# A change to a kernel

A Trainium2 kernel in raw Bass. Each change is traced through the code before it is run; then its result is given, and at the end why.

## The inputs

From the reference program:

~~~python
kernel_name = 'mk_sandwich_d1_jaxref_r4_b4fd83'
~~~

The reference program's inputs, by name, type and shape:

~~~text
L0_attn_x: float32 [2, 2048, 256]
L0_attn_Wq: float32 [256, 256]
L0_attn_Wk: float32 [256, 256]
L0_attn_Wv: float32 [256, 256]
L0_attn_Wo: float32 [256, 256]
L0_ffn_W_r: float32 [256, 256]
L0_ffn_W_k: float32 [256, 256]
L0_ffn_W_v: float32 [256, 256]
L0_ffn_mu_r: float32 [256]
L0_ffn_mu_k: float32 [256]
~~~

## The kernel

This version passes the check below. Parts that the changes do not touch are left out, as marked.

~~~python
from contextlib import ExitStack
from math import factorial
import concourse.bass as bass
from concourse import mybir
P = 128
F32 = mybir.dt.float32
BF16 = mybir.dt.bfloat16
ACT = mybir.ActivationFunctionType
ALU = mybir.AluOpType
AX_X = mybir.AxisListType.X
B, T, D, H = 2, 2048, 256, 16
DH = D // H
HEADS = B * H
BLOCKS = B * T // P
KB = T // P
CB = 4
BC = KB // CB
CHUNKS = B * BC
CT = CB * P
KT = D // P
PARTS = 3
PAIRS = ((0, 0), (0, 1), (0, 2), (1, 0), (1, 1), (2, 0))
ROWS = len(PAIRS) * DH
GROUP = 4
NG = T // GROUP
VW = 32
QC = T // CT
EPS = 1e-6
LN_EPS = 1e-5
SHIFT = 65.0
SINH_TERMS = 14
SR = (DH - 1) * H // 2
LOADS = PARTS
G_FIRST, G_STEPS = 2, 11
X1_POOL = 2
OUT_POOL = 6
OUT_ROOT = 9
NORM_STEPS = {(n // 4, n % 4): (BC + c, part) for n, (c, part) in enumerate((
    (0, "stats"), (1, "stats"), (0, 0), (0, 1), (2, "stats"), (1, 0), (1, 1), (3, "stats"), (2, 0), (2, 1),
    (3, 0), (3, 1)))}
GROUPS_AT = {(BC + 1 + j // 6, j % 6): (j,) for j in range(KB)}
def sandwich(nc, x, wq, wk, wv, wo, wr, wkf, wvf, mus, ident, headsum, sign, diag, out):
    with ExitStack() as ctx:
        def sb(name, shape, dt=F32):
            return ctx.enter_context(nc.sbuf_tensor(name, shape, dt))
        def sem(name):
            return ctx.enter_context(nc.semaphore(name))
        q_parts = nc.dram_tensor("q_parts", (PARTS, B, DH, H, T), BF16, kind="Internal").ap()
        k_parts = nc.dram_tensor("k_parts", (PARTS, B, DH, H, T), BF16, kind="Internal").ap()
        w_sb = {n: sb(f"w_{n}", [P, KT, 2 * SR if n in "qk" else D]) for n in ("q", "k", "v", "o", "r", "kf", "vf")}
        ident_sb = sb("ident_sb", [P, P])
        headsum_sb = sb("headsum_sb", [SR, 2, VW])
        sign_sb = sb("sign_sb", [2 * VW, 1])
        diag_sb = sb("diag_sb", [KB, KB])
        mu_sb = sb("mu_sb", [P, 2, KT])
        omu_sb = sb("omu_sb", [P, 2, KT])
        one_eps = sb("one_eps", [P, 1])
        ln_eps = sb("ln_eps", [P, 1])
        eps_col = sb("eps_col", [P, 1])
        one_col = sb("one_col", [P, 1])
        zero_col = sb("zero_col", [P, KT])
        x_sb = sb("x_sb", [P, BLOCKS, D])
        y_sb = sb("y_sb", [P, BLOCKS, D])
        v_sb = sb("v_sb", [P, BLOCKS, D])
        by_head = "p (g k i) -> p g k i"
        v_heads = v_sb[:, :, :].rearrange("p a b -> p (a b)").rearrange(by_head, g=HEADS, k=KB)
        o_heads = y_sb[:, :, :].rearrange("p a b -> p (a b)").rearrange(by_head, g=HEADS, k=KB)
        work = sb("work", [P, 4 * T])
        clipped, rest = (work[:, n * T:(n + 1) * T].rearrange("p (t n) -> p t n", t=4) for n in range(2))
        root, dim0 = (work[0:2 * VW, (4 + n) * T // 2:(5 + n) * T // 2].rearrange("p (b n) -> p b n", b=2)
                      for n in range(2))
        parts0 = work[0:2 * VW, 3 * T:3 * T + PARTS * CT].bitcast(BF16).rearrange("p (b s n) -> p b s n", b=2, s=PARTS)
        probs = work[:, :].rearrange("p (n q) -> p n q", n=4)
        xT = work[:, 0:2 * KT * (CT + 1)].rearrange("p (b k t) -> p b k t", b=2, k=KT)
        mixed = work[:, T + 16:3 * T + 16].rearrange("p (b w k t) -> p b w k t", b=2, w=2, k=KT)
        mix_prev = v_sb[:, :, :].rearrange("p a b -> p (a b)")[:, 0:4 * KT * CT].rearrange(
            "p (b w k t) -> p b w k t", b=2, w=2, k=KT)
        token = sb("token", [P, 2, CB, D])
        vT = sb("vT", [P, 2, KT, CT])
        square = sb("square", [P, 4, CT])
        unread = sb("unread", [P, 2, D])
        parts = sb("parts", [P, 4, PARTS, CT], BF16)
        qT = sb("qT", [P, 2, T], BF16)
# ... lines 84 to 92 left out
        sc = {n: sb(f"sc_{n}", [P, BLOCKS]) for n in
              ("sd", "rstd", "ss", "y0", "z", "zm", "t", "u", "w", "d", "d0", "inn", "f", "a", "dn", "mean", "var", "m2", "lo", "hi", "shift", "scale")}
        ps = ctx.enter_context(nc.psum_tensor("ps", [P, 8, CT], F32))
        s_const = sem("s_const")
# ... lines 97 to 115 left out
        s_scores, s_exp, s_pv, s_oT, s_otr, s_rden, s_out = map(
            sem, ("s_scores", "s_exp", "s_pv", "s_oT", "s_otr", "s_rden", "s_out"))
        e_token, e_tr, e_trc, e_wo, e_woc, e_ss = map(sem, ("e_token", "e_tr", "e_trc", "e_wo", "e_woc", "e_ss"))
        e_bn0, e_clip, e_bn, e_norm, e_x1, e_bn1 = map(sem, ("e_bn0", "e_clip", "e_bn", "e_norm", "e_x1", "e_bn1"))
        f_token, f_tr, f_xT, f_prev, f_mix, f_k, f_relu, f_sq = map(
            sem, ("f_token", "f_tr", "f_xT", "f_prev", "f_mix", "f_k", "f_relu", "f_sq"))
        f_r, f_sig, f_kv, f_o, f_bn, f_norm = map(sem, ("f_r", "f_sig", "f_kv", "f_o", "f_bn", "f_norm"))
        f_out_pool, f_out = map(sem, ("f_out_pool", "f_out"))
        s_done = sem("s_done")
        N_CONST = 5 + len(w_sb)
        x_blocks = x.rearrange("(n p) d -> p n d", p=P)
        out_blocks = out.rearrange("(n p) d -> p n d", p=P)
        def blocks(t, first, n=1):
            return t[:, bass.ds(first, n), :].rearrange("p n d -> p (n d)")
        def after(eng, semaphore, value):
            if not isinstance(value, int) or value > 0:
                eng.wait_ge(semaphore, value)
        block = ctx.enter_context(nc.Block())
        @block.sync
        def _(sp):
# ... lines 136 to 143 left out
            def store0(c):
                b, cc = c // BC, c % BC
                sp.wait_ge(s_z0, c + 1)
                sp.wait_ge(s_z1, c + 1)
                sp.wait_ge(s_z2, c + 1)
                for n, dst in enumerate((q_parts, k_parts)):
                    sp.dma_start(dst[:, b, 0, :, cc * CT:(cc + 1) * CT].rearrange("s h t -> h s t"),
                                 parts0[n * VW:n * VW + H, c % 2, :, :]).then_inc(s_store0[c % 2], 16)
            def load_head(b, h, buf):
                runs = [(p, PARTS - p, PAIRS.index((p, 0)) * DH) for p in range(PARTS)]
                for p, n, row in runs:
                    sp.dma_start(kT[row:row + n * DH, buf, :],
                                 k_parts[0:n, b, :, bass.ds(h, 1), :].rearrange("s i h t -> s i (h t)")
                                 ).then_inc(s_k[buf], 16)
                for p, n, row in runs:
                    sp.dma_start(qT[row:row + n * DH, buf, :],
                                 q_parts[p:p + 1, b, :, bass.ds(h, 1), :].rearrange("s i h t -> s i (h t)")
                                 .broadcast_to([n, DH, T])).then_inc(s_q[buf], 16)
            def batch_stored(b):
                for t in range(4):
                    sp.wait_ge(s_store[t], 16 * (BC * (b + 1) + (b == 0 and t < 2)))
                for n in range(2):
                    sp.wait_ge(s_store0[n], 32 * BC // 2 * (b + 1))
# ... lines 167 to 189 left out
            for c in range(CHUNKS):
                if c < OUT_POOL:
                    sp.wait_ge(f_out_pool, c + 1)
                else:
                    sp.wait_ge(f_out, c - OUT_POOL + 1)
                sp.dma_start(out_blocks[:, c * CB:(c + 1) * CB, :],
# ... lines 196 to 198 left out
        def _(pool):
            nc.gpsimd.memset(one_eps[:, :], 1.0 + EPS).then_inc(s_memset, 1)
            nc.gpsimd.memset(ln_eps[:, :], LN_EPS).then_inc(s_memset, 1)
            nc.gpsimd.memset(eps_col[:, :], EPS).then_inc(s_memset, 1)
            nc.gpsimd.memset(one_col[:, :], 1.0).then_inc(s_memset, 1)
# ... lines 204 to 209 left out
            def second_rest(c):
                pool.wait_ge(s_z0, c + 1)
                nc.gpsimd.tensor_tensor(dim0[:, c % 2, :], dim0[:, c % 2, :], parts0[:, c % 2, 0, :],
                                        ALU.subtract).then_inc(s_zrest, 1)
            def load_v(g, buf):
                v = v_heads[:, bass.ds(g, 1), :, :].rearrange("p g k i -> p (g k) i")
                nc.gpsimd.tensor_tensor(v_head[:, buf, :, 0:DH], v, one_col[:, :].unsqueeze(2).broadcast_to([P, KB, DH]),
                                        ALU.mult).then_inc(s_vhead, 1)
# ... lines 218 to 230 left out
            pool.wait_ge(s_vcopy, 2 * CHUNKS)
            with pool.Fori(1, HEADS // 2) as i:
                for buf in range(2):
                    pool.wait_ge(s_pv, i * (2 * KB) + (buf - 1) * KB)
                    load_v(i * 2 + buf, buf)
            def gather(c, first=0, heads=H):
                b, cc = c // BC, c % BC
                for j in range(CB):
                    last = nc.gpsimd.tensor_tensor(
                        token[:, c % 2, j, first * DH:(first + heads) * DH].rearrange("p (h i) -> p h i", h=heads),
                        o_heads[:, b * H + first:b * H + first + heads, cc * CB + j, :],
                        one_col[:, :].unsqueeze(2).broadcast_to([P, heads, DH]), ALU.mult)
                return last
            pool.wait_ge(s_out, H)
            for c in range(BC):
                after(pool, e_tr, c - 1)
                gather(c).then_inc(e_token, 1)
            pool.wait_ge(s_out, HEADS - 1)
            for c in range(BC, BC + 2):
                pool.wait_ge(e_tr, c - 1)
                gather(c, 0, H - 1)
            pool.wait_ge(s_out, HEADS)
            for c in range(BC, BC + 2):
                gather(c, H - 1, 1).then_inc(e_token, 1)
            for c in range(BC + 2, CHUNKS):
                pool.wait_ge(e_tr, c - 1)
                gather(c).then_inc(e_token, 1)
            def residual(c):
                pool.wait_ge(e_norm, c + 1)
                nc.gpsimd.tensor_tensor(blocks(x_sb, c * CB, CB), blocks(x_sb, c * CB, CB),
                                        blocks(v_sb, c * CB, CB), ALU.add).then_inc(e_x1, 1)
# ... lines 262 to 269 left out
        def _(act):
            act.wait_ge(s_memset, 8)
            def row_norms(src, done, c, first=0):
                for j in range(CB):
                    blk = c * CB + j
                    after(act, done, blk - first - 1)
                    nc.scalar.activation(unread[:, blk % 2, 1:D], src[:, blk, 1:D], ACT.Square,
                                         accum_out=sc["ss"][:, blk:blk + 1]).then_inc(done, 1)
            asked = [0]
            def answer(dst, src, func, b, bias=None, own=None, n=KB):
                if own:
                    act.wait_ge(*own)
                else:
                    asked[0] += 1
                    act.wait_ge(s_ask, asked[0])
                nc.scalar.activation(sc[dst][:, b * n:(b + 1) * n], sc[src][:, b * n:(b + 1) * n], func,
                                     **({} if bias is None else {"bias": bias[:, 0:1]})).then_inc(s_answer, 1)
            def norm_sd(c):
                act.wait_ge(s_var, c + 1)
                nc.scalar.activation(sc["sd"][:, c * CB:(c + 1) * CB], sc["var"][:, c * CB:(c + 1) * CB], ACT.Sqrt,
                                     bias=ln_eps[:, 0:1]).then_inc(s_sd, 1)
            def norm_squares(c):
                act.wait_ge(s_clip, c + 1)
                row_norms(y_sb, s_ss, c)
            def log_map(b, stage):
                if stage == 0:
                    answer("y0", "ss", ACT.Sqrt, b, one_eps, own=(s_ss, (b + 1) * KB))
                if stage == 1:
                    answer("u", "t", ACT.Sqrt, b)
                    answer("dn", "inn", ACT.Sqrt, b)
                if stage == 2:
                    answer("d", "w", ACT.Ln, b)
            norm_sd(0)
            for c in range(BC):
# ... lines 304 to 309 left out
            def make_square(c, t):
                act.wait_ge(s_clipped, c * 4 + t + 1)
                after(act, s_norms, c)
                nc.scalar.activation(square[0:SR, t, :], clipped[0:SR, t, :], ACT.Square).then_inc(s_square, 1)
            def part0(c, t):
                after(act, s_store[t], 16 * c)
                nc.scalar.activation(parts[0:SR, t, 0, :], clipped[0:SR, t, :], ACT.Copy).then_inc(s_p0, 1)
            def v_copy(c, n):
                b, cc = c // BC, c % BC
                act.wait_ge(s_vps, c * 2 + n + 1)
                for j in range(2):
                    last = nc.scalar.activation(v_heads[:, b * H:(b + 1) * H, cc * CB + n * 2 + j, :],
                                                ps[:, 6 + n, j * D:(j + 1) * D].rearrange("p (h i) -> p h i", h=H),
                                                ACT.Copy)
                last.then_inc(s_vcopy, 1)
            def make_root(c):
                act.wait_ge(s_norms, c + 1)
                after(act, s_dim0, c - 1)
                nc.scalar.activation(root[:, c % 2, :], ps[0:2 * VW, 2, :], ACT.Sqrt,
                                     bias=one_eps[0:2 * VW, 0:1]).then_inc(s_root, 1)
            def part00(c):
                act.wait_ge(s_dim0, c + 1)
                after(act, s_store0[c % 2], 32 * (c // 2))
                nc.scalar.activation(parts0[:, c % 2, 0, :], dim0[:, c % 2, :], ACT.Copy).then_inc(s_z0, 1)
# ... lines 334 to 372 left out
            def exp_map(b):
                answer("u", "ss", ACT.Sqrt, b, eps_col, own=(e_ss, KB) if b == 1 else None)
            def exps(g, first, last=False):
                for kb in range(KB):
                    if last and kb == OUT_ROOT:
                        exp_map(0)
                    if first and kb == 0:
                        act.wait_ge(s_rest, 4 * CHUNKS)
                        act.wait_ge(s_square, 4 * CHUNKS)
                    if first and kb == 1:
                        act.wait_ge(s_p2, 4 * CHUNKS)
                    if first and kb == 2:
                        act.wait_ge(s_z2, CHUNKS)
                    if first and kb == 3:
                        for n in range(2):
                            act.wait_ge(s_store0[n], 32 * CHUNKS // 2)
                    for half in range(2):
                        act.wait_ge(s_scores, g * (2 * KB) + (kb * 2 + half + 1))
                        if not first or kb >= 4:
                            act.wait_ge(s_pv, g * KB + (kb - 3))
                        nc.scalar.activation(
                            probs[:, kb % 4, half * 2 * CT:(half + 1) * 2 * CT].rearrange("p (a q) -> p a q", a=2),
                            ps[:, half * 2:half * 2 + 2, :], ACT.Exp, scale=DH ** -0.5).then_inc(s_exp, 1)
            exps(0, True)
            with act.Fori(0, HEADS // 2 - 1) as i:
                exps(i * 2 + 1, False)
                exps(i * 2 + 2, False)
            exps(HEADS - 1, False, True)
            def out_vT(c):
                act.wait_ge(e_tr, c + 1)
                after(act, e_wo, 2 * (c - 1))
                nc.scalar.activation(vT[:, c % 2, :, :], ps[:, 4:6, :], ACT.Copy).then_inc(e_trc, 1)
            def out(c):
                if c + 1 < CHUNKS:
                    out_vT(c + 1)
                for n in range(2):
                    act.wait_ge(e_wo, c * 2 + n + 1)
                    nc.scalar.activation(blocks(v_sb, c * CB + n * 2, 2), ps[:, 6 + n, :], ACT.Copy).then_inc(e_woc, 1)
                act.wait_ge(e_woc, c * 2 + 2)
                row_norms(v_sb, e_ss, c, KB)
            def out_norm(b):
                answer("y0", "inn", ACT.Sqrt, b, one_eps)
                answer("sd", "var", ACT.Sqrt, b, ln_eps)
            def token_norm(b, n=KB):
                answer("sd", "var", ACT.Sqrt, b, ln_eps, n=n)
            def to_xT(c):
                par = c % 2
                act.wait_ge(f_tr, c + 1)
                after(act, f_mix, 2 * (c - 1))
                if c:
                    act.wait_ge(f_xT, 2 * c)
                nc.scalar.activation(xT[:, par, :, 0], zero_col[:, :] if c % BC == 0 else xT[:, 1 - par, :, CT],
                                     ACT.Copy).then_inc(f_xT, 1)
                nc.scalar.activation(xT[:, par, :, 1:CT + 1], ps[:, 4:6, :], ACT.Copy).then_inc(f_xT, 1)
                act.wait_ge(f_xT, 2 * c + 2)
                for w in range(2):
                    for k in range(KT):
                        last = nc.scalar.activation(mix_prev[:, par, w, k, :], xT[:, par, k, 0:CT], ACT.Copy,
                                                    scale=omu_sb[:, w, k:k + 1])
                    last.then_inc(f_prev, 1)
            def relu_squares(c):
                after(act, f_sq, c * KT)
                for dt in range(KT):
                    act.wait_ge(f_k, c * KT + dt + 1)
                    nc.scalar.activation(square[:, dt, :], ps[:, 2 + dt, :], ACT.Relu).then_inc(f_relu, 1)
                after(act, f_kv, c * 2)
                for dt in range(KT):
                    act.wait_ge(f_relu, c * KT + dt + 1)
                    nc.scalar.activation(square[:, 2 + dt, :], square[:, dt, :], ACT.Square).then_inc(f_sq, 1)
            def gate(c):
                act.wait_ge(f_r, c + 1)
                after(act, f_o, c - 1)
                nc.scalar.activation(vT[:, c % 2, :, :], ps[:, 0:2, :], ACT.Sigmoid).then_inc(f_sig, 1)
            out_norm(0)
            out_vT(BC)
            out(BC)
            out(BC + 1)
            out(BC + 2)
            token_norm(0)
            out(BC + 3)
            to_xT(0)
            exp_map(1)
            for c in range(CHUNKS):
                if c + 1 < CHUNKS and c not in (2, 3, 4):
                    to_xT(c + 1)
                relu_squares(c)
                if c == 5:
                    token_norm(0)
                gate(c)
                if c == 1:
                    to_xT(3)
                    out_norm(1)
                if c == 2:
                    token_norm(2, 2 * CB)
                if c == 3:
                    to_xT(4)
                    token_norm(3, 2 * CB)
                if c == 4:
                    to_xT(5)
                if c == BC + 2:
                    token_norm(2, 2 * CB)
                if c == BC + 3:
                    token_norm(CHUNKS - 2, CB)
            token_norm(CHUNKS - 1, CB)
        @block.vector
        def _(dve):
            links = [0]
            def link(ins):
                links[0] += 1
                ins.then_inc(s_link, 1)
                dve.wait_ge(s_link, links[0])
            def small(name, b, n=KB):
                return sc[name][:, b * n:(b + 1) * n]
            def layer_stats(src, done, c, first=0):
                for j in range(CB):
                    last = nc.vector.bn_stats(stats[:, c * CB + j, :], src[:, c * CB + j, first:D])
                last.then_inc(done, 1)
            def statistic(n, b, size):
                return stats[:, b * size:(b + 1) * size, n:n + 1].rearrange("p n o -> p (n o)")
            def combine_stats(b, size=KB):
                even, odd, m2_even, m2_odd = (statistic(n, b, size) for n in (1, 4, 2, 5))
                a, w, z, mean = (small(n, b, size) for n in ("a", "w", "z", "mean"))
                nc.vector.tensor_tensor(a, even, odd, ALU.subtract)
                nc.vector.tensor_tensor(w, m2_even, m2_odd, ALU.add)
                link(nc.vector.tensor_tensor(z, even, odd, ALU.add))
                nc.vector.tensor_scalar(mean, z, 0.5, None, ALU.mult)
                link(nc.vector.scalar_tensor_tensor(a, a, 0.25, a, ALU.mult, ALU.mult))
                return nc.vector.scalar_tensor_tensor(small("var", b, size), w, 1.0 / D, a, ALU.mult, ALU.add)
            answers = [0]
            def ask(ins):
                ins.then_inc(s_ask, 1)
            def wait_answer():
                answers[0] += 1
                dve.wait_ge(s_answer, answers[0])
            dve.wait_ge(s_memset, 8)
            def norm_stats(c):
                dve.wait_ge(s_x[c], 16)
                layer_stats(x_sb, s_bn, c)
                dve.wait_ge(s_bn, c + 1)
                combine_stats(c, CB).then_inc(s_var, 1)
            def norm(c, half=None):
                if half != 1:
                    dve.wait_ge(s_sd, c + 1)
                    link(nc.vector.reciprocal(small("rstd", c, CB), small("sd", c, CB)))
                for j in range(0 if half != 1 else CB // 2, CB if half != 0 else CB // 2):
                    blk = c * CB + j
                    last = nc.vector.tensor_scalar(y_sb[:, blk, :], x_sb[:, blk, :], sc["mean"][:, blk:blk + 1],
# ... lines 520 to 526 left out
            def log_map(b, stage):
# ... lines 528 to 540 left out
                wait_answer()
                link(nc.vector.tensor_scalar(s["z"], s["y0"], 1.0 + EPS, None, ALU.max))
                link(nc.vector.tensor_scalar(s["dn"], s["z"], -1.0, None, ALU.add))
                ask(nc.vector.scalar_tensor_tensor(s["t"], s["z"], 1.0, s["dn"], ALU.add, ALU.mult))
                link(nc.vector.tensor_tensor(s["d0"], s["y0"], s["z"], ALU.subtract))
                link(nc.vector.tensor_tensor(s["a"], s["d0"], s["d0"], ALU.mult))
                link(nc.vector.tensor_tensor(s["inn"], s["ss"], s["a"], ALU.subtract))
                ask(nc.vector.tensor_scalar(s["inn"], s["inn"], EPS, None, ALU.max))
            norm_stats(0)
            for c in range(BC):
# ... lines 551 to 557 left out
            def to_token(c):
                after(dve, s_tr, c - 1)
                for j in range(CB):
                    blk = c * CB + j
                    last = nc.vector.tensor_scalar(token[:, c % 2, j, :], y_sb[:, blk, :],
                                                   sc["f"][:, blk:blk + 1], None, ALU.mult)
                last.then_inc(s_token, 1)
            def clip(c, t):
                dve.wait_ge(s_proj, c * 4 + t + 1)
                after(dve, s_rest, (c - 1) * 4 + t + 1)
                after(dve, s_square, (c - 1) * 4 + t + 1)
                nc.vector.tensor_scalar(clipped[0:SR, t, :], ps[0:SR, t % 2, :], -5.0, 5.0,
                                        ALU.max, ALU.min).then_inc(s_clipped, 1)
            def later_parts(c, t):
                dve.wait_ge(s_rest, c * 4 + t + 1)
                nc.vector.tensor_copy(parts[0:SR, t, 1, :], rest[0:SR, t, :]).then_inc(s_p1, 1)
                dve.wait_ge(s_p1, c * 4 + t + 1)
                nc.vector.tensor_tensor(parts[0:SR, t, 2, :], rest[0:SR, t, :], parts[0:SR, t, 1, :],
                                        ALU.subtract).then_inc(s_p2, 1)
            def sign(c):
                dve.wait_ge(s_root, c + 1)
                after(dve, s_z2, c - 1)
                nc.vector.tensor_scalar(dim0[:, c % 2, :], root[:, c % 2, :], sign_sb[:, 0:1], None,
                                        ALU.mult).then_inc(s_dim0, 1)
            def later_parts0(c):
                dve.wait_ge(s_zrest, c + 1)
                nc.vector.tensor_copy(parts0[:, c % 2, 1, :], dim0[:, c % 2, :]).then_inc(s_z1, 1)
                dve.wait_ge(s_z1, c + 1)
                nc.vector.tensor_tensor(parts0[:, c % 2, 2, :], dim0[:, c % 2, :], parts0[:, c % 2, 1, :],
                                        ALU.subtract).then_inc(s_z2, 1)
            def sum_groups(g, buf, loaded):
                dve.wait_ge(s_k[buf], loaded)
                for n in range(2):
                    last = nc.vector.tensor_tensor(half_sums[:, n, :], kT[0:ROWS, buf, 2 * n * NG:(2 * n + 1) * NG],
                                                   kT[0:ROWS, buf, (2 * n + 1) * NG:(2 * n + 2) * NG], ALU.add)
                last.then_inc(s_half, 1)
                dve.wait_ge(s_half, g + 1)
                nc.vector.tensor_tensor(group_sums[:, buf, :], half_sums[:, 0, :], half_sums[:, 1, :],
                                        ALU.add).then_inc(s_gsum, 1)
            def max_groups(g, buf, j, bank):
                dve.wait_ge(s_gps, g * KB + (j + 1))
                nc.vector.tensor_reduce(group_max[:, buf, j:j + 1], ps[:, bank, :], AX_X,
                                        ALU.max).then_inc(s_gmax, 1)
            def set_shift(g, buf, bank):
                dve.wait_ge(s_shT, g + 1)
                nc.vector.tensor_scalar(shift_row[:, :], ps[0:KB, bank, 0:P], -1.0 / GROUP, -SHIFT * DH ** 0.5,
                                        ALU.mult, ALU.add).then_inc(s_shrow, 1)
                dve.wait_ge(s_shrow, g + 1)
                nc.vector.tensor_tensor(qT[ROWS:ROWS + KB, buf, :].rearrange("r (j q) -> r j q", j=KB),
                                        shift_row[:, :].unsqueeze(1).broadcast_to([KB, KB, P]),
                                        diag_sb[:, :].unsqueeze(2).broadcast_to([KB, KB, P]),
                                        ALU.mult).then_inc(s_shift, 1)
            def norm_step(c, step):
                n = NORM_STEPS.get((c, step))
                if n and n[1] == "stats":
                    norm_stats(n[0])
                elif n:
                    norm(n[0], n[1])
            def first_maxima(c, step):
                for j in GROUPS_AT.get((c, step), ()):
                    max_groups(0, 0, j, 3)
            to_token(0)
            to_token(1)
            for c in range(CHUNKS):
                if c == BC + 1:
                    sum_groups(0, 0, 16 * LOADS)
                clip(c, 0)
                if c > 0:
# ... lines 626 to 646 left out
                if c + 1 < CHUNKS:
                    first_maxima(c, 5)
                else:
                    set_shift(0, 0, 3)
                if c > 0:
                    later_parts0(c - 1)
# ... lines 653 to 660 left out
            def exp_map(b):
                s = {n: small(n, b) for n in sc}
                if b == 0:
                    even, odd, m2_even, m2_odd = (statistic(n, b, KB) for n in (1, 4, 2, 5))
                    dve.wait_ge(e_bn0, BC)
                    nc.vector.scalar_tensor_tensor(s["a"], even, float(D // 2), even, ALU.mult, ALU.mult)
                    nc.vector.scalar_tensor_tensor(s["t"], odd, float(D // 2 - 1), odd, ALU.mult, ALU.mult)
                    link(nc.vector.tensor_tensor(s["ss"], m2_even, m2_odd, ALU.add))
                    link(nc.vector.tensor_tensor(s["a"], s["a"], s["t"], ALU.add))
                    ask(nc.vector.tensor_tensor(s["ss"], s["ss"], s["a"], ALU.add))
                wait_answer()
                link(nc.vector.tensor_scalar(s["u"], s["u"], 5.0, None, ALU.min))
                nc.vector.tensor_scalar(s["dn"], s["u"], EPS, None, ALU.add)
                link(nc.vector.tensor_tensor(s["t"], s["u"], s["u"], ALU.mult))
                nc.vector.reciprocal(s["dn"], s["dn"])
                link(nc.vector.tensor_scalar(s["a"], s["t"], 1.0 / factorial(2 * SINH_TERMS + 1), None, ALU.mult))
                for k in range(SINH_TERMS - 1, 0, -1):
                    link(nc.vector.scalar_tensor_tensor(s["a"], s["a"], 1.0 / factorial(2 * k + 1), s["t"],
                                                        ALU.add, ALU.mult))
                link(nc.vector.tensor_tensor(s["dn"], s["dn"], s["u"], ALU.mult))
                link(nc.vector.scalar_tensor_tensor(s["f"], s["a"], 1.0, s["dn"], ALU.add, ALU.mult))
                link(nc.vector.reciprocal(s["d"], s["f"]))
                nc.vector.tensor_scalar(s["hi"], s["d"], 8.0, None, ALU.mult)
                link(nc.vector.tensor_scalar(s["lo"], s["d"], -8.0, None, ALU.mult))
            def clip_rows(first, n):
                for c in range(first, first + n):
                    for j in range(CB):
                        blk = c * CB + j
                        last = nc.vector.tensor_scalar(v_sb[:, blk, :], v_sb[:, blk, :], sc["lo"][:, blk:blk + 1],
                                                       sc["hi"][:, blk:blk + 1], ALU.max, ALU.min)
                    last.then_inc(e_clip, 1)
                    dve.wait_ge(e_clip, c + 1)
                    layer_stats(v_sb, e_bn, c, first=1)
            def copy_out(g, buf):
                dve.wait_ge(s_pv, g * KB + KB)
                nc.vector.tensor_copy(oT[:, buf, :], ps[:, 6 + buf, :]).then_inc(s_oT, 1)
            def divide(g, buf):
                dve.wait_ge(s_otr, g + 1)
                tokens = ps[:, 6 + buf, :].rearrange("p (j c i) -> p j c i", j=CB, c=QC)
                nc.vector.reciprocal(rden[:, buf, :, :], tokens[:, :, :, DH:DH + 1].rearrange("p j c o -> p j (c o)")
                                     ).then_inc(s_rden, 1)
                dve.wait_ge(s_rden, g + 1)
                nc.vector.tensor_tensor(
                    o_heads[:, bass.ds(g, 1), :, :].rearrange("p g k i -> p (g k) i").rearrange(
                        "p (c j) i -> p j c i", j=CB),
                    tokens[:, :, :, 0:DH], rden[:, buf, :, :].unsqueeze(3).broadcast_to([P, CB, QC, DH]),
                    ALU.mult).then_inc(s_out, 1)
            def head(g, buf, first, last, loaded):
                if not first:
                    copy_out(g - 1, 1 - buf)
                    divide(g - 1, 1 - buf)
                if not last:
                    sum_groups(g + 1, 1 - buf, loaded)
                    for j in range(KB):
                        max_groups(g + 1, 1 - buf, j, 4 + j % 2)
                    set_shift(g + 1, 1 - buf, 4)
            head(0, 0, True, False, 16 * LOADS)
            with dve.Fori(0, HEADS // 2 - 1) as i:
                head(i * 2 + 1, 1, False, False, i * (16 * LOADS) + 2 * 16 * LOADS)
                head(i * 2 + 2, 0, False, False, i * (16 * LOADS) + 2 * 16 * LOADS)
            head(HEADS - 1, 1, False, True, 0)
            for c in range(BC):
                dve.wait_ge(e_tr, c + 1)
                after(dve, e_wo, 2 * (c - 1))
                nc.vector.tensor_copy(vT[:, c % 2, :, :], ps[:, 4:6, :]).then_inc(e_trc, 1)
                dve.wait_ge(e_wo, c * 2 + 2)
                nc.vector.tensor_copy(blocks(v_sb, c * CB, CB), ps[:, 4:6, :].rearrange("p a b -> p (a b)")
                                      ).then_inc(e_woc, 2)
                dve.wait_ge(e_woc, c * 2 + 2)
                layer_stats(v_sb, e_bn0, c, first=1)
            exp_map(0)
            clip_rows(0, BC)
            copy_out(HEADS - 1, 1)
            divide(HEADS - 1, 1)
            def out_norm(b):
                s = {n: small(n, b) for n in sc}
                even, odd, m2_even, m2_odd = (statistic(n, b, KB) for n in (1, 4, 2, 5))
                ne, no = D // 2, D // 2 - 1
                dve.wait_ge(e_bn, (b + 1) * BC)
                nc.vector.tensor_scalar(s["z"], even, float(ne) / (D - 1), None, ALU.mult)
                nc.vector.tensor_tensor(s["m2"], m2_even, m2_odd, ALU.add)
                link(nc.vector.tensor_tensor(s["a"], even, odd, ALU.subtract))
                nc.vector.scalar_tensor_tensor(s["z"], odd, float(no) / (D - 1), s["z"], ALU.mult, ALU.add)
                link(nc.vector.scalar_tensor_tensor(s["a"], s["a"], float(ne * no) / (D - 1), s["a"], ALU.mult, ALU.mult))
                nc.vector.tensor_tensor(s["z"], s["z"], s["f"], ALU.mult)
                nc.vector.tensor_tensor(s["t"], s["f"], s["f"], ALU.mult)
                link(nc.vector.tensor_tensor(s["m2"], s["m2"], s["a"], ALU.add))
                link(nc.vector.tensor_tensor(s["m2"], s["m2"], s["t"], ALU.mult))
                link(nc.vector.scalar_tensor_tensor(s["a"], s["z"], float(D - 1), s["z"], ALU.mult, ALU.mult))
                ask(nc.vector.tensor_tensor(s["inn"], s["m2"], s["a"], ALU.add))
                wait_answer()
                nc.vector.tensor_tensor(s["w"], s["y0"], s["z"], ALU.subtract)
                link(nc.vector.tensor_tensor(v_sb[:, b * KB:(b + 1) * KB, 0:1].rearrange("p n o -> p (n o)"),
                                             s["y0"], s["d"], ALU.mult))
                link(nc.vector.scalar_tensor_tensor(s["a"], s["w"], float(D - 1) / D, s["w"], ALU.mult, ALU.mult))
                link(nc.vector.tensor_tensor(s["var"], s["m2"], s["a"], ALU.add))
                ask(nc.vector.tensor_scalar(s["var"], s["var"], 1.0 / D, None, ALU.mult))
                link(nc.vector.scalar_tensor_tensor(s["mean"], s["w"], 1.0 / D, s["z"], ALU.mult, ALU.add))
                link(nc.vector.tensor_tensor(s["shift"], s["mean"], s["d"], ALU.mult))
                wait_answer()
                link(nc.vector.reciprocal(s["rstd"], s["sd"]))
                link(nc.vector.tensor_tensor(s["scale"], s["rstd"], s["f"], ALU.mult))
            def normalise(dst, src, c, shift="mean", scale="rstd"):
                for j in range(CB):
                    blk = c * CB + j
                    last = nc.vector.tensor_scalar(dst(j), src[:, blk, :], sc[shift][:, blk:blk + 1],
                                                   sc[scale][:, blk:blk + 1], ALU.subtract, ALU.mult)
                return last
            def attention_norm(c):
                normalise(lambda j: v_sb[:, c * CB + j, :], v_sb, c, "shift", "scale").then_inc(e_norm, 1)
            def add_x(c):
                dve.wait_ge(e_norm, c + 1)
                link(nc.vector.tensor_tensor(blocks(x_sb, c * CB, CB), blocks(x_sb, c * CB, CB),
                                             blocks(v_sb, c * CB, CB), ALU.add))
            def x1_stats(c):
                b, cc = c // BC, c % BC
                if cc < X1_POOL:
                    dve.wait_ge(e_x1, b * X1_POOL + cc + 1)
                layer_stats(x_sb, e_bn1, c)
            def ask_sd(b, done, count, n=KB):
                dve.wait_ge(done, count)
                ask(combine_stats(b, n))
            def take_rstd(b, n=KB):
                wait_answer()
                link(nc.vector.reciprocal(small("rstd", b, n), small("sd", b, n)))
            def to_tokens(c):
                after(dve, f_tr, c - 1)
                normalise(lambda j: token[:, c % 2, j, :], x_sb, c).then_inc(f_token, 1)
            def mix(c):
                after(dve, f_r, c - 1)
                for w in (1, 0):
                    dve.wait_ge(f_prev, c * 2 + 2)
                    for k in range(KT):
                        last = nc.vector.scalar_tensor_tensor(mixed[:, c % 2, w, k, :], xT[:, c % 2, k, 1:CT + 1],
                                                              mu_sb[:, w, k:k + 1], mix_prev[:, c % 2, w, k, :],
                                                              ALU.mult, ALU.add)
                    last.then_inc(f_mix, 1)
            def gated(c):
                dve.wait_ge(f_kv, c * 2 + 2)
                dve.wait_ge(f_sig, c + 1)
                nc.vector.tensor_tensor(blocks(y_sb, c * CB, CB), vT[:, c % 2, :, :].rearrange("p a b -> p (a b)"),
                                        ps[:, 6:8, :].rearrange("p a b -> p (a b)"), ALU.mult).then_inc(f_o, 1)
                dve.wait_ge(f_o, c + 1)
                layer_stats(y_sb, f_bn, c)
            def finish(c):
                normalise(lambda j: y_sb[:, c * CB + j, :], y_sb, c).then_inc(f_norm, 1)
                if c < OUT_POOL:
                    return
                dve.wait_ge(f_norm, c + 1)
                nc.vector.tensor_tensor(blocks(y_sb, c * CB, CB), blocks(y_sb, c * CB, CB),
                                        blocks(x_sb, c * CB, CB), ALU.add).then_inc(f_out, 1)
            out_norm(0)
            for c in range(BC):
                attention_norm(c)
            for c in (2, 3):
                add_x(c)
                x1_stats(c)
            x1_stats(0)
            x1_stats(1)
            ask_sd(0, e_bn1, BC)
            take_rstd(0)
            to_tokens(0)
            to_tokens(1)
            mix(0)
            exp_map(1)
            to_tokens(2)
            mix(1)
            clip_rows(4, 2)
            mix(2)
            gated(0)
            to_tokens(3)
            clip_rows(6, 2)
            out_norm(1)
            attention_norm(4)
            attention_norm(5)
            mix(3)
            attention_norm(6)
            attention_norm(7)
            gated(1)
            x1_stats(4)
            x1_stats(5)
            ask_sd(2, e_bn1, 6, 2 * CB)
            add_x(6)
            x1_stats(6)
            take_rstd(2, 2 * CB)
            to_tokens(4)
            gated(2)
            add_x(7)
            mix(4)
            x1_stats(7)
            ask_sd(3, e_bn1, 8, 2 * CB)
            take_rstd(3, 2 * CB)
            to_tokens(5)
            gated(3)
            to_tokens(6)
            mix(5)
            to_tokens(7)
            gated(4)
            mix(6)
            ask_sd(0, f_bn, BC)
            take_rstd(0)
            for c in (0, 1, 2):
                finish(c)
            mix(7)
            gated(5)
            ask_sd(2, f_bn, 6, 2 * CB)
            finish(3)
            gated(6)
            take_rstd(2, 2 * CB)
# ... lines 870 to 879 left out
        def _(pe):
            pe.wait_ge(s_const, 16 * N_CONST)
            def transposes(par, done):
                for k in range(KT):
                    for j in range(CB):
                        last = nc.tensor.transpose(ps[:, 4 + k, j * P:(j + 1) * P],
                                                   token[:, par, j, k * P:(k + 1) * P], ident_sb[:, :])
                last.then_inc(done, 1)
            def by_token(bank, j, left, w):
                for k in range(KT):
                    last = nc.tensor.matmul(ps[:, bank, (j % 2) * D:(j % 2 + 1) * D], left[:, k, j * P:(j + 1) * P],
                                            w[:, k, :], start=(k == 0), stop=(k == KT - 1))
                return last
            def by_dim(bank, dt, w, right, rows=P):
                for k in range(KT):
                    last = nc.tensor.matmul(ps[0:rows, bank, :], w[:, k, dt * rows:(dt + 1) * rows], right[:, k, :],
                                            start=(k == 0), stop=(k == KT - 1))
                return last
            def turn(c):
                pe.wait_ge(s_token, c + 1)
                after(pe, s_vT, c)
                transposes(c % 2, s_tr)
            def project(c, t):
                after(pe, s_clipped, c * 4 + t - 1)
                by_dim(t % 2, t % 2, w_sb["q" if t < 2 else "k"], vT[:, c % 2], SR).then_inc(s_proj, 1)
            def norms(c):
                pe.wait_ge(s_square, c * 4 + 4)
                after(pe, s_root, c)
                for dt in range(2):
                    for n in range(2):
                        last = nc.tensor.matmul(ps[n * VW:(n + 1) * VW, 2, :], headsum_sb[:, dt, :],
                                                square[0:SR, 2 * n + dt, :], start=(dt == 0), stop=(dt == 1))
                last.then_inc(s_norms, 1)
            def values(c, n):
                after(pe, s_vcopy, (c - 1) * 2 + n + 1)
                for j in range(2):
                    last = by_token(6 + n, 2 * n + j, vT[:, c % 2], w_sb["v"])
                last.then_inc(s_vps, 1)
            def group_scores(g, buf, j, bank):
                if j == 0:
                    pe.wait_ge(s_gsum, g + 1)
                    after(pe, s_shrow, g)
                after(pe, s_gmax, g * KB + (j if bank == 3 else j - 1))
                nc.tensor.matmul(ps[:, bank, :], qT[0:ROWS, buf, j * P:(j + 1) * P], group_sums[:, buf, :],
                                 start=True, stop=True).then_inc(s_gps, 1)
            def turn_max(g, buf, bank):
                pe.wait_ge(s_gmax, g * KB + KB)
                nc.tensor.transpose(ps[0:KB, bank, 0:P], group_max[:, buf, :], ident_sb[:, :]).then_inc(s_shT, 1)
            def first_groups(c, step):
                for j in GROUPS_AT.get((c, step), ()):
                    group_scores(0, 0, j, 3)
            turn(0)
            for c in range(CHUNKS):
# ... lines 933 to 936 left out
                if c == BC + 1:
                    pe.wait_ge(s_q[0], 16 * LOADS)
                first_groups(c, 0)
                project(c, 1)
# ... lines 941 to 945 left out
                if c + 1 < CHUNKS:
# ... lines 947 to 950 left out
                    turn(c + 1)
                else:
                    project(c, 3)
                    turn_max(0, 0, 3)
                    values(c, 1)
            norms(CHUNKS - 1)
            def scores(g, buf, kb, half):
                if kb == 0 and half == 0:
                    pe.wait_ge(s_shift, g + 1)
                after(pe, s_exp, g * (2 * KB) + (kb * 2 + half - 1))
                for n in range(2):
                    q0 = (half * 2 + n) * CT
                    last = nc.tensor.matmul(ps[:, half * 2 + n, :], kT[0:ROWS + KB, buf, kb * P:(kb + 1) * P],
                                            qT[0:ROWS + KB, buf, q0:q0 + CT], start=True, stop=True)
                last.then_inc(s_scores, 1)
            def weigh(g, buf, kb):
                pe.wait_ge(s_exp, g * (2 * KB) + (kb * 2 + 2))
                if kb == 0:
                    pe.wait_ge(s_vhead, g + 1)
                    after(pe, s_out, g - 1)
                for c in range(QC):
                    last = nc.tensor.matmul(ps[c * VW:(c + 1) * VW, 6 + buf, :], v_head[:, buf, kb, :],
                                            probs[:, kb % 4, c * CT:(c + 1) * CT], start=(kb == 0), stop=(kb == KB - 1))
                last.then_inc(s_pv, 1)
            def turn_out(g, buf):
                pe.wait_ge(s_oT, g + 1)
                for j in range(CB):
                    last = nc.tensor.transpose(ps[:, 6 + buf, j * P:(j + 1) * P], oT[:, buf, j * P:(j + 1) * P], ident_sb[:, :])
                last.then_inc(s_otr, 1)
            def turn_attention(c):
                pe.wait_ge(e_token, c + 1)
                after(pe, e_trc, c)
                after(pe, e_woc, 2 * min(c, BC))
                transposes(c % 2, e_tr)
            def out_product(c, bank):
                pe.wait_ge(e_trc, c + 1)
                for n in range(2):
                    after(pe, e_woc, (c - 1) * 2 + n + 1)
                    for j in range(2):
                        last = by_token(bank + n, 2 * n + j, vT[:, c % 2], w_sb["o"])
                    last.then_inc(e_wo, 1)
            def head(g, buf, first, last, loaded):
                for kb in range(KB):
                    scores(g, buf, kb, 1)
                    if kb > 0:
                        weigh(g, buf, kb - 1)
                    elif not first:
                        weigh(g - 1, 1 - buf, KB - 1)
                    if kb + 1 < KB:
                        scores(g, buf, kb + 1, 0)
                    elif not last:
                        scores(g + 1, 1 - buf, 0, 0)
                    if kb == 1 and not first:
                        turn_out(g - 1, 1 - buf)
                    if kb == G_FIRST and not last:
                        pe.wait_ge(s_q[1 - buf], loaded)
                    if G_FIRST <= kb < G_FIRST + G_STEPS and not last:
                        for j in range((kb - G_FIRST) * KB // G_STEPS, (kb - G_FIRST + 1) * KB // G_STEPS):
                            group_scores(g + 1, 1 - buf, j, 4 + j % 2)
                    if kb == G_FIRST + G_STEPS and not last:
                        turn_max(g + 1, 1 - buf, 4)
                    if last and kb < 2 * BC:
                        if kb % 2 == 0:
                            turn_attention(kb // 2)
                        else:
                            out_product(kb // 2, 4)
            pe.wait_ge(s_memset, 8)
            pe.wait_ge(s_clipped, 4 * CHUNKS)
            pe.wait_ge(s_root, CHUNKS)
            pe.wait_ge(s_vcopy, 2 * CHUNKS)
            scores(0, 0, 0, 0)
            head(0, 0, True, False, 16 * LOADS)
            with pe.Fori(0, HEADS // 2 - 1) as i:
                head(i * 2 + 1, 1, False, False, i * (16 * LOADS) + 2 * 16 * LOADS)
                head(i * 2 + 2, 0, False, False, i * (16 * LOADS) + 2 * 16 * LOADS)
            head(HEADS - 1, 1, False, True, 0)
            weigh(HEADS - 1, 1, KB - 1)
            turn_out(HEADS - 1, 1)
            pe.wait_ge(s_out, HEADS)
            turn_attention(BC)
            for c in range(BC, CHUNKS):
                pe.wait_ge(e_trc, c + 1)
                if c + 1 < CHUNKS:
                    turn_attention(c + 1)
                out_product(c, 6)
            def turn_tokens(c):
                pe.wait_ge(f_token, c + 1)
                after(pe, f_xT, 2 * c)
                transposes(c % 2, f_tr)
            pe.wait_ge(e_woc, 2 * CHUNKS)
            turn_tokens(0)
            turn_tokens(1)
            def product_k(c):
                pe.wait_ge(f_mix, 2 * c + 1)
                for dt in range(KT):
                    after(pe, f_relu, (c - 1) * KT + dt + 1)
                    by_dim(2 + dt, dt, w_sb["kf"], mixed[:, c % 2, 1]).then_inc(f_k, 1)
            def product_r(c):
                pe.wait_ge(f_mix, 2 * c + 2)
                after(pe, f_sig, c)
                for j in range(CB):
                    last = by_token(j // 2, j, mixed[:, c % 2, 0], w_sb["r"])
                last.then_inc(f_r, 1)
            def product_kv(c):
                pe.wait_ge(f_sq, c * KT + KT)
                after(pe, f_o, c)
                for n in range(2):
                    for j in range(2):
                        last = by_token(6 + n, 2 * n + j, square[:, 2:4], w_sb["vf"])
                    last.then_inc(f_kv, 1)
            product_k(0)
            product_r(0)
            for c in range(CHUNKS):
                late = c in (2, 3)
                if c + 2 < CHUNKS and not late and c != 4:
                    turn_tokens(c + 2)
                if c in (3, 4):
                    product_kv(c)
                if c == 4:
                    turn_tokens(c + 2)
                if c + 1 < CHUNKS:
                    product_k(c + 1)
                if c not in (3, 4):
                    product_kv(c)
                if c + 1 < CHUNKS:
                    product_r(c + 1)
                if late:
                    turn_tokens(c + 2)
def kernel(L0_attn_x, L0_attn_Wq, L0_attn_Wk, L0_attn_Wv, L0_attn_Wo, L0_ffn_W_r, L0_ffn_W_k, L0_ffn_W_v,
           L0_ffn_mu_r, L0_ffn_mu_k):
    import numpy as np
    import concourse.bacc as bacc
    from concourse.bass_utils import run_bass_kernel_spmd
    ident = np.eye(P, dtype=np.float32)
    row = np.arange(2 * SR).reshape(2, SR).T
    headsum = (row[:, :, None] % H == np.arange(VW)).astype(np.float32)
    sign = np.where(np.arange(2 * VW) < VW, -1.0, 1.0).astype(np.float32)[:, None]
    def dim_major(w):
        return np.ascontiguousarray(np.asarray(w).reshape(H, DH, D)[:, 1:].transpose(2, 1, 0).reshape(D, 2 * SR))
# ... lines 1090 to 1100 left out
    }
    nc = bacc.Bacc("TRN2", target_bir_lowering=False, num_devices=1)
    args = [nc.dram_tensor(f"in_{n}", a.shape, mybir.dt.from_np(a.dtype), kind="ExternalInput").ap()
            for n, a in arrays.items()]
    args.append(nc.dram_tensor("out_0", (B * T, D), F32, kind="ExternalOutput").ap())
# ... lines 1106 to 1109 left out
~~~

## The check

Each version is built for the chip and then run in the instruction-level simulator with its race detector on. The run must end, and the outputs must be finite and agree with the reference within bounds. A version can fail by a data race, a semaphore race, a deadlock, NaN or inf, wrong values, a read of memory that it has not written, or a refusal by the build. The simulator fills memory that was never written with NaN and refuses most reads of bytes that still belong to an earlier tile.

## Change 1, to the kernel above

~~~diff
--- before.py
+++ after.py
@@ -447,10 +447,10 @@
             out_vT(BC)
             out(BC)
             out(BC + 1)
+            token_norm(0)
             out(BC + 2)
-            token_norm(0)
+            to_xT(0)
             out(BC + 3)
-            to_xT(0)
             exp_map(1)
             for c in range(CHUNKS):
                 if c + 1 < CHUNKS and c not in (2, 3, 4):
@@ -1026,20 +1026,21 @@
             head(HEADS - 1, 1, False, True, 0)
             weigh(HEADS - 1, 1, KB - 1)
             turn_out(HEADS - 1, 1)
+            def turn_tokens(c):
+                pe.wait_ge(f_token, c + 1)
+                after(pe, f_xT, 2 * c)
+                transposes(c % 2, f_tr)
             pe.wait_ge(s_out, HEADS)
             turn_attention(BC)
             for c in range(BC, CHUNKS):
                 pe.wait_ge(e_trc, c + 1)
                 if c + 1 < CHUNKS:
                     turn_attention(c + 1)
+                else:
+                    turn_tokens(0)
                 out_product(c, 6)
-            def turn_tokens(c):
-                pe.wait_ge(f_token, c + 1)
-                after(pe, f_xT, 2 * c)
-                transposes(c % 2, f_tr)
+            turn_tokens(1)
             pe.wait_ge(e_woc, 2 * CHUNKS)
-            turn_tokens(0)
-            turn_tokens(1)
             def product_k(c):
                 pe.wait_ge(f_mix, 2 * c + 1)
                 for dt in range(KT):
~~~

### Trace

**1. The diff.**
- Hunk 1 (scalar engine): `token_norm(0)` moves ahead of `out(BC + 2)`, and `to_xT(0)` moves ahead of `out(BC + 3)`. It touches `sc` slices, `xT`, `mix_prev` (inside `v_sb`), `s_ask`/`s_answer`, `f_tr`, `f_xT`, `f_prev`.
- Hunk 2 (tensor engine): `turn_tokens` is defined earlier. `turn_tokens(0)` runs in trip c=7 before `out_product(7, 6)`, and `turn_tokens(1)` runs before the wait on `e_woc` 16. It touches PSUM banks 4 and 5, `token`, `f_token`, `f_tr`.

**2. Are the asks still matched?** Scalar answers stay in the order `out_norm(0)` (two), `token_norm(0)`, then `exp_map(1)`, which has its own wait on `e_ss`. The vector engine waits for them in the same order: two in `out_norm(0)`, one in `take_rstd(0)`, one in `exp_map(1)`. The counts agree.

**3. Can it deadlock?** The third ask needs `e_bn1` ≥ 4, hence `out_norm(0)`, `attention_norm(0..3)`, and the residuals of chunks 0 and 1. None of these needs `out(6)`. Scalar `out(6)` needs `e_wo` 14, which comes from tensor trip c=6, before `turn_tokens(0)`. Trip 7 waits for `e_trc` 8 (from `out_vT(7)` in `out(6)`), then `f_token` 1. `to_xT(0)` receives `f_tr` 1, then `out(7)` receives `e_wo` 16 from `out_product(7)`. `turn_tokens(1)` needs `f_xT` 2, which `to_xT(0)` posts. No cycle appears in the printed lines.

**4. Banks 4 and 5.** `transposes(7)` fills them and `out_vT(7)` reads them, posting `e_trc` 8. Tensor trip 7 has `pe.wait_ge(e_trc, c + 1)` = 8 before `turn_tokens(0)`. The second overwrite is held by `after(pe, f_xT, 2 * c)` = 2, posted by the copy out of those banks. The output products of this loop use banks 6 and 7, and `product_kv(0)` still follows the wait on `e_woc` 16. The banks are ordered.

**5. Does the early `to_xT(0)` overwrite live `v_sb`?** `mix_prev` with par 0 covers 2·2·512 = 2048 floats, or blocks 0..7, chunks 0 and 1. The readers there are the residuals, and `x1_stats(0)` and `x1_stats(1)` wait on `e_x1` 1 and 2 before `to_tokens(0)` posts `f_token`. That chain reaches `f_tr` 1. `out(7)` writes blocks 28..31, which are disjoint. The `xT` bytes overlay `probs`, whose last reader, `weigh(HEADS - 1, 1, KB - 1)`, precedes this chain.

**6. Who still reads `token` when the vector engine refills it?** `to_tokens(c)` has only `after(dve, f_tr, c - 1)`, which is −1 and 0 for c=0 and c=1, so neither waits. Pool `gather(6)` and `gather(7)` wrote slots 0 and 1, and the tensor engine reads them in `turn_attention(6)` and `turn_attention(7)`, completing as `e_tr` 7 and 8. The order must come from the third answer.

Before the change, that answer followed `out(6)`, whose first line calls `out_vT(7)` with `act.wait_ge(e_tr, c + 1)` = 8. Both slots were released by then.

After the change, it follows only `out(5)`, which calls `out_vT(6)`, waiting for `e_tr` 7. Slot 0 is released. Slot 1 is not covered by that wait.

**7. Does another path cover slot 1?** `out(5)` also waits on `e_wo` 12, from `out_product(5)`. Trip c=5 issues `turn_attention(6)` then `out_product(5)`; `turn_attention(7)` comes in trip 6, after `e_trc` 7. So `e_wo` 12 is earlier than the read.

`e_x1` places pool's residuals after `gather(7)` in pool issue order, but `gather(7)` waits only for `e_tr` 6 and itself precedes the tensor read. The vector engine's own `e_tr` waits stop at c=3, value 4. Its waits on `e_bn`, `e_clip`, `e_norm` and `e_bn1` do not depend on `e_tr` 8 in the printed lines. Some closing pool lines, near the `residual` calls, are left out; the printed `residual` has no such wait.

Thus `normalise(lambda j: token[:, c % 2, j, :], ...)` for c=1 writes `token[:, 1]` with nothing ordering it after `transposes(1, e_tr)` for chunk 7. The Trainium architecture page says engines run independently and synchronise only through semaphores, so likely timing does not order them.

**8. Weighing.** Deadlock, PSUM banks and `mix_prev` close. The lost `e_tr` 8 ordering on `token[:, 1]` remains: an SBUF write-after-read between vector and tensor engines, which would be reported as a data race before any value comparison. The usual schedule may still finish the transposes first, so wrong values are less likely than a race report. The forecast is a data race.

Verdict before the run: it fails with a data race (chance of passing: 10 in 100).

### Result

The version failed with a data race.

~~~text
RaceCondition: Single-core race (core 0)
WRITE(token) without proper synchronization with prior op READ(token) which is PE instruction #5097, but this WRITE is only synchronized with PE instructions through #5096.
Prior Instruction I-4910 :  PE Matmult wait:S[e_woc]>=8 out=[dt.float32@ps_set+2048:[[4096, 128], [1, 128]]] in=[dt.float32@ident_sb_set:[[128, 128], [1, 128]], dt.float32@token_set+1024:[[2048, 128], [1, 128]]] start_tensor_calc=True stop_tensor_calc=True is_transpose=True tile_size=(128, 128) tile_position=(0, 0) 
Current Instruction I-2932 : DVE TensorScalarPtr out=[dt.float32@token_set+1024:[[2048, 128], [1, 256]]] in=[dt.float32@x_sb_set+1024:[[8192, 128], [1, 256]], dt.float32@sc_mean_set+4:[[32, 128], [1, 1]], dt.float32@sc_rstd_set+4:[[32, 128], [1, 1]]] op0=AluOpType.subtract reverse0=False op1=AluOpType.mult reverse1=False apply_transpose=False is_tensor_scalar_addr=False is_scalar_tensor_tensor=False is_tensor_tensor_scan=False negate_second_output=False 
~~~

## Trying a fix

Steps 6 and 7 name it: `token_set+1024` is slot 1, `sc_mean_set+4` is block 4, hence `to_tokens(1)`. #5097, with `e_woc` ≥ 8, is chunk 7's first transpose. The moved `token_norm(0)` is the line; the refill itself must wait for `e_tr` 8.

~~~diff
--- before.py
+++ after.py
@@ -821,4 +821,5 @@
             take_rstd(0)
             to_tokens(0)
+            dve.wait_ge(e_tr, CHUNKS)
             to_tokens(1)
             mix(0)
~~~

`e_tr` 8 is posted by the last transpose of chunk 7, so slot 1 is released before the vector engine writes it. That transpose needs `e_trc` 7, from `out(5)`, and `e_token` 8, neither of which needs `to_tokens(1)`, so no cycle arises. Slot 0 keeps its order through `out_vT(6)`. The remaining risk is a second race hidden by the first around the earlier `to_xT(0)`, though its bytes and banks appear ordered. Chance of passing: 90 in 100.

The patched version passed the check.

The run confirms that the added `dve.wait_ge(e_tr, CHUNKS)` clears the race and that no hidden race or deadlock follows under the check; the patched version was not run on a chip. The patch cures the fault: it adds just the order that refilling slot 1 needs. It gives up only a refill that overlaps chunk 7's transposes, and both early moves stay. Slot 0 needs no such wait.

## Why change 1 failed

The rule is that a buffer may be refilled only after a wait that covers, itself or through a chain of waits, its last read by another engine. The code shows it, and the Trainium skill's architecture page calls unsynchronised access by independent engines a real hazard. Before the change the refill was protected only indirectly, by the place of an answer in the scalar engine's order. Change 1 put that answer ahead of the wait for `e_tr` 8, so on a chip the tensor engine could transpose tokens already overwritten; the version was not run on a chip.

The trace in hindsight. Steps 6 and 7 decided it, and they hold. The result settles the doubt over pool lines left out near `residual`: none of them restored the order. The bank closing in step 4 rests on printed lines, and the deadlock closing in step 3 also on the left-out calls of `residual`; the message tests neither, and the patched version ran to the end without a report against them. No second fault showed.

To carry over. When a request or answer is moved earlier past other work on one engine, list the waits it used to follow, and check whether another engine relied on them to reuse a buffer whose own wait does not cover the last read, such as one that is zero on the first trips.
